# A change to a kernel

A Trainium2 kernel in raw Bass. Each change is traced through the code before it is run; then its result is given, and at the end why.

## The inputs

The reference program's inputs, by name, type and shape:

~~~text
x: float32 [4, 512, 256]
ctx_1024: float32 [4, 512, 256]
fside_Bx16xSxS2_0: float32 [4, 16, 512, 512]
fside_SxS2_0: float32 [512, 512]
mask_Bx1xSxS2_ik1: int32 [4, 1, 512, 512]
mask_BxS2_bf0: bool [4, 512]
L0_xattn_Wq: float32 [256, 256]
L0_xattn_Wk: float32 [256, 256]
L0_xattn_Wv: float32 [256, 256]
L0_xattn_Wo: float32 [256, 256]
L0_ffn_Wq: float32 [256, 256]
L0_ffn_bq: float32 [256]
L0_ffn_Wk: float32 [256, 256]
L0_ffn_bk: float32 [256]
L0_ffn_Wv: float32 [256, 256]
L0_ffn_bv: float32 [256]
L0_ffn_Wo: float32 [256, 256]
L0_ffn_bo: float32 [256]
L0_ffn_router_w: float32 [256, 1]
L0_ffn_router_b: float32 [1]
L0_ffn_W1: float32 [4, 256, 1024]
L0_ffn_b1: float32 [4, 1024]
L0_ffn_W2: float32 [4, 1024, 256]
L0_ffn_b2: float32 [4, 256]
L0_ffn_ln1_g: float32 [256]
L0_ffn_ln1_b: float32 [256]
L0_ffn_ln2_g: float32 [256]
L0_ffn_ln2_b: float32 [256]
L1_xattn_Wq: float32 [256, 256]
L1_xattn_bq: float32 [256]
L1_xattn_Wk: float32 [256, 256]
L1_xattn_bk: float32 [256]
L1_xattn_Wv: float32 [256, 256]
L1_xattn_bv: float32 [256]
L1_xattn_Wo: float32 [256, 256]
L1_xattn_bo: float32 [256]
L1_ffn_gate_w: float32 [256, 16]
L1_ffn_gate_b: float32 [16]
L1_ffn_ew1: float32 [16, 256, 512]
L1_ffn_ew3: float32 [16, 256, 512]
L1_ffn_ew2: float32 [16, 512, 256]
L1_ffn_sw1: float32 [2, 256, 512]
L1_ffn_sw3: float32 [2, 256, 512]
L1_ffn_sw2: float32 [2, 512, 256]
~~~

## The kernel

This version passes the check below. Parts that the changes do not touch are left out, as marked.

~~~python
from contextlib import ExitStack
import concourse.bass as bass
from concourse import mybir
from concourse.alu_op_type import AluOpType as ALU
F32 = mybir.dt.float32
F32R = mybir.dt.float32r
BF16 = mybir.dt.bfloat16
I32 = mybir.dt.int32
U32 = mybir.dt.uint32
ACT = mybir.ActivationFunctionType
AX = mybir.AxisListType.X
P = 128
B, S, D, H = 4, 512, 256, 16
DK = D // H
STRIP = 2 * DK
N = B * S
NT = N // P
ST = S // P
KD = D // P
NBH = B * H
AUX = 4 * DK
GROUP = 4
NG = NBH // GROUP
SHIFT = AUX + 32
BEHIND = 6
# ... lines 26 to 31 stand in the diff
E0, FF0 = 4, 1024
E1, FF1, TOPK = 16, 512, 2
CAP = -(-N * TOPK // E1 * 5 // 4)
NSH = 2
FSH = NSH * FF1
L0_TILES = N // P + E0 - 1
MF = FF0 // P
L0_SLOTS = L0_TILES * P
L1_SLOTS = E1 * CAP
DROP_ROW = L1_SLOTS
# ... lines 42 to 72 stand in the diff
    def __call__(self, ins):
        ins.then_inc(self.sem, 1)
        self.k += 1
        return ins
    def wait(self):
        self.eng.wait_ge(self.sem, self.value())
    def value(self):
        at = self.base + self.k
        return at if self.loop is None else self.loop * self.rate + at
    def enter(self, loop, rate):
        self.base, self.k, self.loop, self.rate = self.base + self.k, 0, loop, rate
    def leave(self, trips):
        assert self.k == self.rate, (self.k, self.rate)
        self.base, self.k, self.loop = self.base + trips * self.rate, 0, None
class Program:
    def __init__(self, nc, t, out):
        self.nc, self.t, self.out, self.ctx = nc, t, out, ExitStack()
        self.n_sem, self.used = 0, []
    def sem(self, name, ctx=None):
        self.n_sem += 1
        self.used.append(self.nc.alloc_semaphore(f"{name}_{self.n_sem}"))
        return self.used[-1]
# ... lines 95 to 98 left out
    def sb(self, name, shape, dt=F32, ctx=None):
        self.n_sem += 1
        return (ctx or self.ctx).enter_context(self.nc.sbuf_tensor(f"{name}_{self.n_sem}", shape, dt))
# ... lines 102 to 104 left out
    def dram(self, name, shape, dt=F32):
        return self.nc.dram_tensor(name, shape, dt, kind="Internal").ap()
# ... lines 107 to 109 left out
        self.zeros = self.sb("zeros", [P, D])
        self.Z = self.sb("Z", [P, NT, D + 1])
# ... lines 112 to 121 left out
        self.s_qk, self.s_c = ([self.sem(n) for _ in range(2)] for n in ("s_qk", "s_c"))
        self.s_f, self.s_m = [self.sem("s_f") for _ in range(4)], self.sem("s_m")
    def load(self, block):
        s_x = [self.sem("s_x") for _ in range(B)]
# ... lines 126 to 131 left out
        def _(eng):
            eng.memset(self.ident[:], 0.0).then_inc(s_c, 1)
            eng.wait_ge(s_c, 1)
            eng.affine_select(out=self.ident[:], in_=self.ident[:], compare_op=ALU.not_equal, fill=1.0,
                              base=0, pattern=[[-1, P]], channel_multiplier=1).then_inc(s_c, 1)
# ... lines 137 to 144 left out
    def normalise(self, block, chain_sem, s_mv, s_rs, s_z, dst, src, ctx, gain=None, shift=None, before=None, ready=None):
# ... lines 146 to 186 left out
    def turn_rows(self, block, ctx, bank, banks, src, nat, featT, before=None, normal=False):
# ... lines 188 to 194 left out
        def tensor(eng, tenant_gone=None):
# ... lines 196 to 222 left out
        self.s_w = self.sem("s_w")
# ... lines 224 to 241 left out
    def project(self, src, nat, qT, kvT, context, q_scale, QS, KS, biased=True, fetch=None, normal=False, mask=None, first=False, ring=None, ahead=None):
        nc = self.nc
        with ExitStack() as ctx:
# ... lines 245 to 253 left out
            s_st = [self.sem("s_st", ctx) for _ in range(4)]
# ... lines 255 to 267 left out
            with nc.Block() as block:
# ... lines 269 to 273 left out
                def _(eng):
# ... lines 275 to 283 left out
                    for n, (x, c, m) in enumerate(jobs):
# ... lines 285 to 294 left out
                        if ahead is not None and n >= N_FIRST_BOTH + 2:
# ... lines 296 to 298 left out
                            at = n - N_FIRST_BOTH - 2
# ... lines 300 to 388 left out
    def load_third(self, eng, QS, KS, q, k, slot, pair, third, sem):
        heads = slice(2 * pair, 2 * pair + 2)
        half = AUX // 2
        if third == 0:
            eng.dma_start(q[0:half, slot].bitcast(F32), QS[heads].rearrange("h d r s -> (d r) h s")).then_inc(sem, 16)
            eng.dma_start(k[0:half, slot].bitcast(F32), KS[heads].rearrange("h d r s -> (d r) h s")).then_inc(sem, 16)
            return
        part = third - 1
        rows = slice(half + part * DK, half + (part + 1) * DK)
        eng.dma_start(q[rows, slot].bitcast(F32), QS[heads][:, :, part].rearrange("h d s -> d h s")).then_inc(sem, 16)
        eng.dma_start(k[rows, slot].bitcast(F32), KS[heads][:, :, 1 - part].rearrange("h d s -> d h s")).then_inc(sem, 16)
    def load_two(self, eng, QS, KS, q, k, slot, pair, sem):
        quarter = AUX // 2
        for j in range(2):
# ... lines 403 to 405 left out
            eng.dma_start(q[low:low + quarter, slot, j, :].bitcast(F32), rows).then_inc(sem, 16)
            eng.dma_start(q[high:high + quarter, slot, j, :].bitcast(F32), rows).then_inc(sem, 16)
            eng.dma_start(k[low:low + quarter, slot, :].bitcast(F32), KS[head].rearrange("d r s -> (d r) s")).then_inc(sem, 16)
            for part in range(2):
                eng.dma_start(k[high + 1 - part:high + quarter:2, slot, :].bitcast(F32), KS[head, :, part]).then_inc(sem, 16)
# ... lines 411 to 416 left out
    def finish_group(self, eng, pB, rec, O, g, s_b, s_r, s_n):
        o = pB.rearrange("p (t h d) -> p t h d", t=ST, h=GROUP)
        b, h = divmod(g * GROUP, H)
        eng.wait_ge(s_b, g + 1)
        need(eng, s_n, g)
        eng.reciprocal(rec[:], o[:, :, :, DK:DK + 1]).then_inc(s_r, 1)
# ... lines 423 to 429 stand in the diff
                q, k = self.q, self.k
            else:
# ... lines 432 to 438 left out
            slots = 2 if mask is not None else 4
# ... lines 440 to 444 left out
            names = ("s_s", "s_x", "s_nm", "s_pad", "s_p", "s_t", "s_ea", "s_ed", "s_o", "s_oc", "s_b", "s_r", "s_n")
            s_s, s_x, s_nm, s_pad, s_p, s_t, s_ea, s_ed, s_o, s_oc, s_b, s_r, s_n = (self.sem(n, ctx) for n in names)
            if mask is not None:
                s_qk, s_f = ahead
            else:
                s_qk, s_f, s_c, s_m = self.s_qk, self.s_f, self.s_c, self.s_m
            per_group = mask is not None
            load = self.load_pair if per_group else self.load_two
            loads = 96 if per_group else 160
# ... lines 454 to 462 stand in the diff
                            of = mask[n * GROUP // H]
                        else:
                            need(eng, s_x, 4 * (n - slots + 1))
                            of = side[n]
                        eng.dma_start(M[:, n % slots], of).then_inc(s_f[n % slots], 16)
                    def load_common(b):
                        need(eng, s_m, H * (b - 1))
                        eng.dma_start(C[:, b % 2], common[b]).then_inc(s_c[b % 2], 16)
# ... lines 471 to 476 stand in the diff
                            load(eng, QS, KS, q, k, pair % 2, pair, s_qk[pair % 2])
                        if not per_group and i + slots < NBH:
                            load_bias(i + slots)
                        if per_group and i % GROUP == 0 and 1 < i // GROUP + 1 < NG:
# ... lines 481 to 488 stand in the diff
                            b = i // H
                            if i % H == 0:
                                eng.wait_ge(s_c[b % 2], 16 * (b // 2 + 1))
                            eng.wait_ge(s_f[slot], 16 * (turn + 1))
                            eng.tensor_tensor(M[:, slot], C[:, b % 2], M[:, slot], ALU.subtract).then_inc(s_m, 1)
                @block.tensor
                def _(eng):
                    def scores(i, qt):
                        pair, j = divmod(i, 2)
                        if j == 0 and qt == 0:
                            eng.wait_ge(s_qk[pair % 2], loads * (pair // 2 + 1))
# ... lines 500 to 505 left out
                        eng.matmul(pS[:, qt % 2, :], of, by, start=True, stop=True).then_inc(s_s, 1)
# ... lines 507 to 516 left out
                    def back(at):
                        g = at // GROUP
                        if g > NG:
                            return
                        eng.wait_ge(s_oc, g)
                        need(eng, s_n, g - 1)
                        for t in range(ST):
                            ins = eng.transpose(pB[:, t * P:(t + 1) * P], OT[:, t * P:(t + 1) * P], self.ident[:])
                        ins.then_inc(s_b, 1)
# ... lines 526 to 604 left out
    def attention_direct(self, QS, KS, O, fetch, ring, XS, s_qk):
        nc = self.nc
        LAG = 6
        with ExitStack() as ctx:
# ... lines 609 to 619 left out
            s_s, s_x, s_pad, s_nt, s_nc, s_t, s_e, s_o, s_oc, s_b, s_r, s_n = (self.sem(n, ctx) for n in names)
# ... lines 621 to 636 left out
            blank = self.sb("blank", [P, L0_SLOTS // P, ROW], ctx=ctx)
            s_id, s_zero = self.sem("s_id", ctx), self.sem("s_zero", ctx)
# ... lines 639 to 697 left out
                    def back(g):
                        eng.wait_ge(s_oc, g)
                        empty("values", g, 0)
                        for qt in range(ST):
                            ins = eng.transpose(bank("values", g, 0)[:, qt * P:(qt + 1) * P], OT[:, qt * P:(qt + 1) * P], self.ident[:])
                        ins.then_inc(s_b, 1)
# ... lines 704 to 765 left out
    def output(self, O, biased, base, dst, z, affine=None, fetch=None):
# ... lines 767 to 773 left out
            py = self.ps("py", [P, 4, 512], ctx)
# ... lines 775 to 882 left out
            oh = self.sb("oh", [P, E0, NT], ctx=ctx)
# ... lines 884 to 1028 left out
        self.w1 = self.sb("w1", [P, 4, KD, FF0], ctx=ctx)
        self.w2 = self.sb("w2", [P, E0, MF, D], ctx=ctx)
# ... lines 1031 to 1041 left out
        t, slot = self.t, i % 4
        e = eng.value_load(tile_expert[0:1, i:i + 1], min_val=0, max_val=E0 - 1)
        one = bass.ds(e, 1)
# ... lines 1045 to 1049 left out
        w1, w2, b1, b2 = self.w1, self.w2, self.b1, self.b2
        with ExitStack() as ctx:
            xs = self.sb("xs", [P, 4, ROW], ctx=ctx)
            xT = self.sb("xT", [P, 2, KD, P], ctx=ctx)
            hT = self.sb("hT", [P, 2, MF, P], ctx=ctx)
            ys = self.sb("ys", [P, 2, D], ctx=ctx)
# ... lines 1056 to 1063 left out
            px = self.ps("px", [P, 2, 512], ctx)
            ph = self.ps("ph", [P, 4, 512], ctx)
            py = self.ps("py", [P, 2, 512], ctx)
            s_x, s_xt, s_h, s_hv, s_ha, s_y, s_yb = (self.sem(n, ctx) for n in ("s_x", "s_xt", "s_h", "s_hv", "s_ha", "s_y", "s_yb"))
            s_ch, s_var, s_dev, s_yo = (self.sem(n, ctx) for n in ("s_ch", "s_var", "s_dev", "s_yo"))
            s_xs = [self.sem("s_xs", ctx) for _ in range(4)]
            s_st = [self.sem("s_st", ctx) for _ in range(2)]
# ... lines 1071 to 1163 left out
                    def up(a, half):
                        need(eng, (s_ha, s_hv)[half], a - 1)
                        for m in range(MF // 2):
                            f = (half * (MF // 2) + m) * P
                            for k in range(KD):
                                ins = eng.matmul(ph[:, a % 2 * 2 + half, m * P:(m + 1) * P], w1[:, a % 4, k, f:f + P], xT[:, a % 2, k, :],
                                                 start=(k == 0), stop=(k == KD - 1))
                        ins.then_inc(s_h, 1)
# ... lines 1172 to 1197 left out
    def queries(self, YS, x, z, zT, q_scale, QS, KS, common, side):
        nc = self.nc
        with ExitStack() as ctx:
# ... lines 1201 to 1212 left out
            s_g = [self.sem("s_g", ctx) for _ in range(B)]
            s_qs = [self.sem("s_qs", ctx) for _ in range(4)]
            NQ = B * KD
            s_zero = self.sem("s_zero", ctx)
            def by_blocks(n):
                return whole[:, n % 2, :].rearrange("c (a q) -> c q a", q=ST)
            with nc.Block() as block:
# ... lines 1220 to 1303 left out
                def _(eng):
# ... lines 1305 to 1311 left out
                    for b in range(B):
# ... lines 1313 to 1329 left out
                        for n in rows:
                            eng.tensor_scalar(z[:, n, :], x[:, n, :], mv[:, n, 0:1], rs[:, n:n + 1], ALU.subtract, ALU.mult).then_inc(s_z, 1)
                    for b in range(B - 3, B):
                        rest(b)
    def route_and_share(self, src, z, zT, w_k, oh, scatter, XS, YS, common_out):
        with ExitStack() as ctx:
            lgG, asG = (self.sb(n, [P, 2, P], ctx=ctx) for n in ("lgG", "asG"))
            pt = self.ps("pt", [P, 2, 512], ctx)
            with self.nc.Block() as block:
                turn_rows, take_rows, s_zT = self.turn_rows(block, ctx, pt, 2, src, z[:, :, 0:D], zT, normal=True)
                @block.scalar
                def _(eng):
                    take_rows(eng)
                choose, turn = self.top2_gate(block, ctx, pt, zT, w_k, oh, lgG, asG)
                counts, s_ix = self.top2_capacity(block, ctx, pt, lgG, asG, oh, scatter)
                shared = self.shared(block, ctx, z, zT, common_out, scatter, s_ix, XS, YS)
                @block.tensor
                def _(eng):
                    def between():
                        if counts:
                            counts.pop(0)(eng)
                    turn_rows(eng)
                    eng.wait_ge(s_zT, KD * B)
                    choose(eng)
                    shared(eng, range(0, 1), lambda: None)
                    counts[:0] = [lambda eng: None] * 3 + [turn]
                    shared(eng, range(1, B), between)
                    while counts:
                        between()
    def top2_gate(self, block, ctx, pt, zT, w_k, oh, lgG, asG):
        nc, t = self.nc, self.t
        G = [P, NT, E1]
# ... lines 1362 to 1368 stand in the diff
        grouped = self.sb("grouped", [P, 2, 2, P], ctx=ctx)
        def per_token(a):
            return a[:].unsqueeze(2).to_broadcast(G)
        def per_expert(a):
            return a[:].unsqueeze(1).to_broadcast(G)
        @block.sync
        def _(eng):
            eng.dma_start(gw[:], t["L1_ffn_gate_w"].rearrange("(k p) e -> p k e", p=P)).then_inc(s_w, 16)
            eng.dma_start(gb[:], t["L1_ffn_gate_b"].partition_broadcast(P)).then_inc(s_w, 16)
# ... lines 1378 to 1381 left out
        def choose(eng):
            eng.wait_ge(s_w, 32)
# ... lines 1384 to 1395 left out
        def _(eng):
            eng.wait_ge(s_d, 1)
            eng.activation(sc[:], tmp[:], ACT.Exp).then_inc(s_e, 1)
        @block.vector
        def _(eng):
# ... lines 1401 to 1430 left out
            do.wait()
            eng.sem_inc(s_as, 1)
# ... lines 1433 to 1435 left out
            do.wait()
        return choose, turn
    def top2_capacity(self, block, ctx, pt, lgG, asG, oh, scatter):
        R = [P, 2 * P]
        G = [P, NT, E1]
        flip = self.sb("flip", R, I32, ctx=ctx)
        hi, lo, t0, t1 = (self.sb(n, R, ctx=ctx) for n in ("hi", "lo", "t0", "t1"))
        thr, cand, bit, cnt, want, gain, first, off = (self.sb(n, [P, 1], ctx=ctx) for n in
                                                       ("thr", "cand", "bit", "cnt", "want", "gain", "first", "off"))
        e_of = self.sb("e_of", [P, 1], I32, ctx=ctx)
# ... lines 1446 to 1452 stand in the diff
        total = pt[:, 0, 2 * P:2 * P + 1]
        @block.gpsimd
        def _(eng):
            do = Chain(eng, s_c)
            do(eng.iota(own[:], pattern=[[N, TOPK], [P, NT]], base=DROP_ROW, channel_multiplier=1,
                        allow_small_or_imprecise_dtypes=True))
            do(eng.iota(e_of[:], pattern=[[0, 1]], base=0, channel_multiplier=1))
            do(eng.memset(before[:], 0.0))
            def near(a, groups):
                do.wait()
                do(eng.affine_select(out=a[:], in_=a[:], compare_op=ALU.not_equal, fill=1.0, base=groups * E1,
                                     pattern=[[-1, P]], channel_multiplier=1))
            for groups in range(1, P // E1):
                near(before, groups)
            do.wait()
# ... lines 1468 to 1471 left out
        def add_up(matrix, n):
            def part(eng):
# ... lines 1474 to 1485 left out
        def _(eng):
# ... lines 1487 to 1541 left out
            zeros = self.zeros[:, 0:2 * P]
# ... lines 1543 to 1549 left out
            eng.sem_inc(s_k, 1)
# ... lines 1551 to 1555 left out
            do.wait()
# ... lines 1557 to 1562 left out
            then(eng.tensor_tensor(idx[:], idx[:], kk[:], ALU.mult))
            then(eng.tensor_tensor(idx[:], idx[:], own[:], ALU.add))
            then(eng.tensor_copy(scatter[:], idx[:]))
            eng.sem_inc(s_ix, 1)
        return parts, s_ix
    def shared(self, block, ctx, z, zT, out, scatter, s_ix, XS, YS):
        t = self.t
        MF = FSH // P
        w1, w3 = (self.sb(n, [P, KD, FSH], ctx=ctx) for n in ("w1", "w3"))
        w2 = self.sb("w2", [P, MF, D], ctx=ctx)
# ... lines 1573 to 1581 stand in the diff
                for k in range(KD):
# ... lines 1583 to 1593 stand in the diff
            else:
                eng.wait_ge(s_last, n - MF * (B - 1))
        def down(eng, c, between):
            for j in range(ST):
                n = c * ST + j
                if j == 0:
                    multiplied(eng, (c + 1) * MF)
                need(eng, s_x, n - 1)
                for m in range(MF):
                    ins = eng.matmul(py[:, n % 2, 0:D], g[:, c % 2, m, j * P:(j + 1) * P], w2[:, m, :],
                                     start=(m == 0), stop=(m == MF - 1))
                    if m == MF // 2:
                        between()
                ins.then_inc(s_y, 1)
                between()
        def tensor(eng, batches, between):
            for c in batches:
                if c == 0:
                    eng.wait_ge(s_w, 80)
                for m in range(MF):
# ... lines 1614 to 1621 left out
                    ins.then_inc(s_h, 1)
# ... lines 1623 to 1628 left out
        def _(eng):
            def take(c):
                for j in range(ST):
                    n = c * ST + j
                    eng.wait_ge(s_y, n + 1)
                    eng.copy(out[:, n, :], py[:, n % 2, 0:D]).then_inc(s_x, 1)
            for c in range(B):
                for m in range(MF):
                    q = c * MF + m
                    eng.wait_ge(s_h, q + 1)
                    multiplied(eng, q - 1)
                    eng.activation(act[:, q % 2, :], p1[:, q % 2, :], ACT.Silu).then_inc(s_a, 1)
                    eng.copy(p3c[:, q % 2, :], p3[:, q % 2, :]).then_inc(s_a, 1)
                if c:
                    take(c - 1)
# ... lines 1644 to 1659 stand in the diff
                    eng.wait_ge(s_a, (q + 1) * 2)
                    need(eng, s_y, (c - 1) * ST)
                    eng.tensor_tensor(g[:, c % 2, m, :], act[:, q % 2, :], p3c[:, q % 2, :], ALU.mult).then_inc(s_g, 1)
            for n in range(NT):
# ... lines 1664 to 1670 stand in the diff
        @block.vector
        def _(eng):
            c = B - 1
            for m in range(MF):
                q = c * MF + m
                eng.wait_ge(s_a, (q + 1) * 2)
# ... lines 1677 to 1809 stand in the diff
            s_g, s_ch = [self.sem("s_g", ctx) for _ in range(4)], self.sem("s_ch", ctx)
            s_b, s_o = self.sem("s_b", ctx), self.sem("s_o", ctx)
            with nc.Block() as block:
                @block.sync
                def _(eng):
                    for b in range(B):
                        for k in range(TOPK):
                            rows = slice(k * N + b * S, k * N + (b + 1) * S)
                            eng.dma_start(y[:, b * ST:(b + 1) * ST, k, :], YS[rows].rearrange("(t p) d -> p t d", p=P)).then_inc(s_g[b], 16)
                    for b in range(B):
                        eng.wait_ge(s_b, b + 1)
                        eng.dma_start(self.out[b].rearrange("(t p) d -> p t d", p=P), x[:, b * ST:(b + 1) * ST, :]).then_inc(s_o, 16)
                    eng.wait_ge(s_o, 16 * B)
# ... lines 1823 to 1830 stand in the diff
                            for n in range(b * ST, (b + 1) * ST):
                                do(eng.scalar_tensor_tensor(out=x[:, n, :], in0=y[:, n, k, :], scalar=w_k[:, k, n:n + 1], in1=x[:, n, :],
                                                            op0=ALU.mult, op1=ALU.add))
                            do.wait()
                        eng.sem_inc(s_b, 1)
def build(nc, t, out):
    p = Program(nc, t, out)
    with p.ctx:
        early = ExitStack()
        p.place(early)
        QS = p.dram("q_stacks", [NBH, DK, 2, S])
        KS = p.dram("k_stacks", [NBH, DK, 2, S])
        Z = p.Z[:, :, 0:D]
# ... lines 1844 to 1846 left out
        p.place_out(middle)
        first_half = ExitStack()
# ... lines 1849 to 1854 stand in the diff
            s_qk, s_f = ([p.sem(n) for _ in range(2)] for n in ("s_qk", "s_f"))
            with ExitStack() as inner:
                zT = p.sb("zT", [P, KD, N], ctx=inner)
                cT = p.sb("cT", [P, KD, N], ctx=inner)
                p.project(p.x, Z, zT, cT, t["ctx_1024"], DK ** -0.5, QS, KS, biased=False, mask=mask, first=True, ahead=(p.q, p.k, s_qk, s_f),
                          fetch=lambda eng: p.load_weights(eng, t["L0_xattn_Wq"], t["L0_xattn_Wk"], t["L0_xattn_Wv"], None, None, None))
# ... lines 1861 to 1867 stand in the diff
            xx = p.sb("xx", [P, NT, D + 1], ctx=ctx)
            O = xx[:, :, 0:D]
            rw = p.sb("rw", [P, D], ctx=ctx)
            rb = p.sb("rb", [P, 1], ctx=ctx)
            slot = p.sb("slot", [P, NT], U32, ctx=ctx)
            tile_expert = p.sb("tile_expert", [P, L0_TILES], I32, ctx=ctx)
            XS = p.dram("top1_in", [L0_SLOTS, ROW])
            YS = p.dram("top1_out", [N + L0_SLOTS, D])
            with ExitStack() as inner:
                ring = [p.sb(n, [P, RING, 2, S], F32R, ctx=inner) for n in ("rq", "rk")]
                s_qk = [p.sem("s_qk") for _ in range(RING)]
# ... lines 1879 to 1883 left out
                p.s_w = p.sem("s_w")
                s_rw = p.sem("s_rw")
                def fetch(eng, pair):
# ... lines 1887 to 1898 left out
            with ExitStack() as inner:
                p.expert_rows(inner)
                with ExitStack() as deep:
                    cT = p.sb("cT", [P, KD, N], ctx=deep)
                    p.s_ctx = [p.sem("s_ctx") for _ in range(B)]
                    def fetch(eng):
# ... lines 1905 to 1913 left out
        with ExitStack() as ctx:
            side = t["fside_Bx16xSxS2_0"].rearrange("b h (p t) k -> (b h) p t k", p=P)
            p.place_side(ctx)
            with ExitStack() as inner:
                zT = p.sb("zT", [P, KD, N], ctx=inner)
                p.queries(YS, p.x, Z, zT, -DK ** -0.5 / 2, QS, KS, common, side)
            p.attention_turned(QS, KS, Z, lambda eng: p.load_out(eng, g["Wo"], g["bo"]), common=common, side=side)
            p.output(Z, True, p.x, p.x, Z)
        middle.close()
        early.close()
        with ExitStack() as ctx:
            w_k = p.sb("w_k", [P, TOPK, NT], ctx=ctx)
# ... lines 1926 to 1938 stand in the diff
    import numpy as np
# ... lines 1940 to 1958 left out
~~~

## The check

Each version is built for the chip and then run in the instruction-level simulator with its race detector on. The run must end, and the outputs must be finite and agree with the reference within bounds. A version can fail by a data race, a semaphore race, a deadlock, NaN or inf, wrong values, a read of memory that it has not written, or a refusal by the build. The simulator fills memory that was never written with NaN and refuses most reads of bytes that still belong to an earlier tile.

## Change 1, to the kernel above

~~~diff
--- before.py
+++ after.py
@@ -26,6 +26,7 @@
 RING = 5
 N_FIRST_BOTH = 8
 FILL = 192
+BLANK = 4
 EPS = 1e-5
 LOWEST = -3.0e38
 HIGHEST = 3.0e38
@@ -42,31 +43,9 @@
 L1_ROWS = DROP_ROW + TOPK * N
 ROW = D + 1
 CAP_TILES = [(s, min(P, CAP - s)) for s in range(0, CAP, P)]
-class Step:
-    def __init__(self, i, half, odd, quarter, slot):
-        self.i, self.half, self.odd, self.quarter, self.slot = i, half, odd, quarter, slot
-    def back(self, n):
-        return Step(self.i - n, self.half + (self.odd - n) // 2, (self.odd - n) % 2,
-                    self.quarter + (self.slot - n) // 4, (self.slot - n) % 4)
-def steps(eng, step, trips, behind=2, body=4):
-    assert trips % body == 0 and body % 4 == 0
-    def plain(i):
-        step(Step(i, i // 2, i % 2, i // 4, i % 4))
-    for i in range(body):
-        plain(i)
-    with eng.Fori(1, trips // body) as v:
-        for j in range(body):
-            step(Step(v * body + j, v * (body // 2) + j // 2, j % 2, v * (body // 4) + j // 4, j % 4))
-    for i in range(trips, trips + behind):
-        plain(i)
 def need(eng, sem, value):
     if not isinstance(value, int) or value > 0:
         eng.wait_ge(sem, value)
-def unfused(eng, spare, i):
-    if not isinstance(i, int):
-        eng.sem_inc(spare, 1)
-def inside(i, trips):
-    return not isinstance(i, int) or 0 <= i < trips
 class Chain:
     def __init__(self, eng, sem):
         self.eng, self.sem, self.base, self.k, self.loop, self.rate = eng, sem, 0, 0, None, 0
@@ -423,7 +402,7 @@
         eng.wait_ge(s_r, g + 1)
         eng.tensor_tensor(O[:, b * ST:(b + 1) * ST, h * DK:(h + GROUP) * DK].rearrange("p t (h d) -> p t h d", d=DK),
                           o[:, :, :, 0:DK], rec[:].to_broadcast([P, ST, GROUP, DK]), ALU.mult).then_inc(s_n, 1)
-    def attention_turned(self, QS, KS, O, fetch, mask=None, common=None, side=None, ahead=None):
+    def attention_turned(self, QS, KS, O, fetch, mask=None, common=None, side=None, ahead=None, rows=None):
         nc = self.nc
         with ExitStack() as ctx:
             if mask is not None:
@@ -454,9 +433,25 @@
             def bias_of(i):
                 n = i // GROUP if per_group else i
                 return n % slots, n // slots
+            if rows is not None:
+                XS, YS = rows
+                blank = self.sb("blank", [P, 2, BLANK, ROW], ctx=ctx)
+                s_id, s_yz = (self.sem(n, ctx) for n in ("s_id", "s_yz"))
+                s_bl = [self.sem("s_bl", ctx) for _ in range(2)]
+                chunks = L1_SLOTS // P // BLANK
             with nc.Block() as block:
                 @block.sync
                 def _(eng):
+                    def write_blank(i):
+                        c, at = divmod(i - 6, 4)
+                        if at == 0 and 0 <= c < chunks:
+                            eng.wait_ge(s_id, c + 3)
+                            eng.dma_start(XS[0:L1_SLOTS].rearrange("(p r) d -> p r d", p=P)[:, c * BLANK:(c + 1) * BLANK],
+                                          blank[:, c % 2]).then_inc(s_bl[c % 2], 16)
+                        c, at = divmod(i - 4, 2)
+                        if at == 0 and 0 <= c < TOPK * N // P // 2:
+                            eng.dma_start(YS[c * 2 * P:(c + 1) * 2 * P].rearrange("(p r) d -> p r d", p=P),
+                                          self.zeros[:, 0:D].unsqueeze(1).to_broadcast([P, 2, D])).then_inc(s_yz, 16)
                     def load_bias(n):
                         if per_group:
                             need(eng, s_x, 4 * GROUP * (n - slots + 1))
@@ -471,6 +466,8 @@
                     for i in range(NBH):
                         if i == NBH // 2:
                             fetch(eng)
+                        if rows is not None:
+                            write_blank(i)
                         if i % 2 == 1 and i + 3 < NBH:
                             pair = (i + 3) // 2
                             need(eng, s_s, 8 * (pair - 1))
@@ -481,8 +478,19 @@
                             load_bias(i // GROUP + 1)
                         if not per_group and i % H == H // 2 and i // H + 1 < B:
                             load_common(i // H + 1)
+                    if rows is not None:
+                        for s in s_bl:
+                            eng.wait_ge(s, 16 * chunks // 2)
+                        eng.wait_ge(s_yz, 16 * (TOPK * N // P // 2))
                 @block.gpsimd
                 def _(eng):
+                    if rows is not None:
+                        for half in range(2):
+                            eng.memset(blank[:, half, :, 0:D], 0.0).then_inc(s_id, 1)
+                        for c in range(chunks):
+                            need(eng, s_bl[c % 2], 16 * (c // 2))
+                            eng.iota(blank[:, c % 2, :, D:ROW].bitcast(I32), pattern=[[1, BLANK], [0, 1]], base=TOPK * N + c * BLANK,
+                                     channel_multiplier=L1_SLOTS // P).then_inc(s_id, 1)
                     if not per_group:
                         for i in range(4, NBH):
                             slot, turn = bias_of(i)
@@ -1362,7 +1370,7 @@
         gw = self.sb("gw", [P, KD, E1], ctx=ctx)
         gb = self.sb("gb", [P, E1], ctx=ctx)
         rev = self.sb("rev", [P, E1], ctx=ctx)
-        lg, sc, tmp = (self.sb(n, G, ctx=ctx) for n in ("lg", "sc", "tmp"))
+        lg, sc, tmp = self.per_choice = [self.sb(n, G, ctx=ctx) for n in ("lg", "sc", "tmp")]
         m = self.sb("m", [P, NT], ctx=ctx)
         s_w, s_c, s_l, s_ch, s_d, s_e, s_as, s_t = (self.sem(n, ctx) for n in
                                                    ("s_w", "s_c", "s_l", "s_ch", "s_d", "s_e", "s_as", "s_t"))
@@ -1446,7 +1454,7 @@
         same = self.sb("same", [P, P], ctx=ctx)
         before = self.sb("before", [P, P], ctx=ctx)
         own = self.sb("own", [P, TOPK, NT], ctx=ctx)
-        pos, kept, tmp = (self.sb(n, G, ctx=ctx) for n in ("pos", "kept", "tmp"))
+        pos, kept, tmp = self.per_choice
         pk, kk, idx = (self.sb(n, [P, TOPK, NT], ctx=ctx) for n in ("pk", "kk", "idx"))
         s_c, s_ch, s_k, s_t, s_q, s_r, s_ix = (self.sem(n, ctx) for n in ("s_c", "s_ch", "s_k", "s_t", "s_q", "s_r", "s_ix"))
         BITS = 16
@@ -1573,9 +1581,8 @@
         act, p3c = (self.sb(n, [P, 2, S], ctx=ctx) for n in ("act", "p3c"))
         g = self.sb("g", [P, 2, MF, S], ctx=ctx)
         p1, p3, py = (self.ps(n, [P, 2, 512], ctx) for n in ("p1", "p3", "py"))
-        s_w, s_h, s_a, s_g, s_y, s_x, s_zero = (self.sem(n, ctx) for n in ("s_w", "s_h", "s_a", "s_g", "s_y", "s_x", "s_zero"))
-        s_s, s_id, s_id2, s_last = (self.sem(n, ctx) for n in ("s_s", "s_id", "s_id2", "s_last"))
-        blank = self.sb("blank", [P, L1_SLOTS // P, ROW], ctx=ctx)
+        s_w, s_h, s_a, s_g, s_y, s_x = (self.sem(n, ctx) for n in ("s_w", "s_h", "s_a", "s_g", "s_y", "s_x"))
+        s_s, s_id2, s_last = (self.sem(n, ctx) for n in ("s_s", "s_id2", "s_last"))
         @block.sync
         def _(eng):
             for w, src in ((w1, t["L1_ffn_sw1"]), (w3, t["L1_ffn_sw3"])):
@@ -1583,11 +1590,11 @@
                     eng.dma_start(w[:, k].rearrange("p (s f) -> p s f", s=NSH),
                                   src[:, k * P:(k + 1) * P, :].rearrange("s p f -> p s f")).then_inc(s_w, 16)
             eng.dma_start(w2[:], t["L1_ffn_sw2"].rearrange("s (m p) d -> p (s m) d", p=P)).then_inc(s_w, 16)
-            eng.wait_ge(s_id, 3)
-            eng.dma_start(XS[0:L1_SLOTS].rearrange("(p r) d -> p r d", p=P), blank[:]).then_inc(s_zero, 16)
-            eng.dma_start(YS[0:TOPK * N].rearrange("(p r) d -> p r d", p=P),
-                          self.zeros[:, 0:D].unsqueeze(1).to_broadcast([P, TOPK * N // P, D])).then_inc(s_zero, 16)
-            eng.wait_ge(s_zero, 32)
+            for i in range(4):
+                self.load_expert_weights(eng, i)
+            eng.wait_ge(s_s, 16 * NT * TOPK)
+            for i in range(4):
+                self.load_expert_rows(eng, XS, i)
         def multiplied(eng, n):
             if n <= MF * (B - 1):
                 need(eng, s_g, n)
@@ -1644,16 +1651,13 @@
             take(B - 1)
         def dispatch(eng, k, n):
             if k == 0 and n == 0:
+                eng.wait_ge(s_id2, 1)
                 eng.wait_ge(s_ix, 1)
-                eng.wait_ge(s_zero, 32)
             eng.indirect_dma_start(out=XS, out_offset=bass.IndirectOffsetOnAxis(ap=scatter[:, k, n:n + 1], axis=0),
                                    in_=z[:, n, :], in_offset=None).then_inc(s_s, 16)
         @block.gpsimd
         def _(eng):
-            eng.iota(z[:, :, D:ROW].bitcast(I32), pattern=[[P, NT], [0, 1]], base=0, channel_multiplier=1).then_inc(s_id, 1)
-            eng.memset(blank[:, :, 0:D], 0.0).then_inc(s_id, 1)
-            eng.iota(blank[:, :, D:ROW].bitcast(I32), pattern=[[1, L1_SLOTS // P], [0, 1]], base=TOPK * N,
-                     channel_multiplier=L1_SLOTS // P).then_inc(s_id, 1)
+            eng.iota(z[:, :, D:ROW].bitcast(I32), pattern=[[P, NT], [0, 1]], base=0, channel_multiplier=1).then_inc(s_id2, 1)
             for c in range(B - 1):
                 for m in range(MF):
                     q = c * MF + m
@@ -1664,7 +1668,7 @@
                 dispatch(eng, 0, n)
             eng.wait_ge(s_s, 16 * NT)
             eng.iota(z[:, :, D:ROW].bitcast(I32), pattern=[[P, NT], [0, 1]], base=N, channel_multiplier=1).then_inc(s_id2, 1)
-            eng.wait_ge(s_id2, 1)
+            eng.wait_ge(s_id2, 2)
             for n in range(NT):
                 dispatch(eng, 1, n)
             eng.wait_ge(s_s, 16 * NT * TOPK)
@@ -1677,133 +1681,163 @@
                 need(eng, s_y, (c - 1) * ST)
                 eng.tensor_tensor(g[:, c % 2, m, :], act[:, q % 2, :], p3c[:, q % 2, :], ALU.mult).then_inc(s_last, 1)
         return tensor
-    def experts(self, XS, YS):
-        nc, t = self.nc, self.t
+    def place_experts(self, ctx):
         MF = FF1 // P
-        NTL = len(CAP_TILES)
+        self.ew1, self.ew3 = (self.sb(n, [P, 4, KD, FF1], ctx=ctx) for n in ("w1", "w3"))
+        self.ew2 = self.sb("w2", [P, 4, MF, D], ctx=ctx)
+        self.xs = self.sb("xs", [P, 4, len(CAP_TILES), ROW], ctx=ctx)
+        self.third_id = self.sb("third_id", [P, 2, 2], ctx=ctx)
+        self.s_ew = [self.sem("s_ew") for _ in range(4)]
+    def load_expert_weights(self, eng, i):
+        slot = i % 4
+        for w, src in ((self.ew1, "L1_ffn_ew1"), (self.ew3, "L1_ffn_ew3"), (self.ew2, "L1_ffn_ew2")):
+            eng.dma_start(w[:, slot], self.t[src][i].rearrange("(k p) f -> p k f", p=P)).then_inc(self.s_ew[slot], 16)
+    def load_expert_rows(self, eng, XS, i):
+        slot, (s3, n3) = i % 4, CAP_TILES[-1]
+        for j, (s, rows) in enumerate(CAP_TILES):
+            eng.dma_start(self.xs[0:rows, slot, j, :], XS[i * CAP + s:i * CAP + s + rows, :]).then_inc(self.s_ew[slot], 16)
+        eng.dma_start(self.third_id[i % 2 * n3:i % 2 * n3 + n3, i // 2 % 2, :], XS[i * CAP + s3:i * CAP + s3 + n3, D - 1:ROW]).then_inc(self.s_ew[slot], 16)
+    def experts(self, XS, YS, common, x):
+        nc = self.nc
+        MF = FF1 // P
+        assert [n for _, n in CAP_TILES] == [P, P, P // 2]
+        THIRD = CAP_TILES[-1][0]
         with ExitStack() as ctx:
-            w1, w3 = (self.sb(n, [P, 4, KD, FF1], ctx=ctx) for n in ("w1", "w3"))
-            w2 = self.sb("w2", [P, 4, MF, D], ctx=ctx)
-            xs = self.sb("xs", [P, 4, NTL, ROW], ctx=ctx)
+            w1, w3, w2, xs, third_id = self.ew1, self.ew3, self.ew2, self.xs, self.third_id
             xT = self.sb("xT", [P, 2, KD, CAP], ctx=ctx)
             act = self.sb("act", [P, 2, CAP], ctx=ctx)
-            g = self.sb("g", [P, 2, MF, CAP], ctx=ctx)
-            ys = self.sb("ys", [P, 2, NTL, D], ctx=ctx)
+            g = self.sb("g", [P, 3, MF, CAP], ctx=ctx)
+            ys = self.sb("ys", [P, 2, 2, D], ctx=ctx)
+            y3 = self.sb("y3", [P, 2, D], ctx=ctx)
             px = self.ps("px", [P, KD, 512], ctx)
             p1 = self.ps("p1", [P, 2, 512], ctx)
             p3 = self.ps("p3", [P, 2, 512], ctx)
             py = self.ps("py", [P, 2, 512], ctx)
             s_x, s_xt, s_h, s_a, s_g, s_y, s_yb = (self.sem(n, ctx) for n in ("s_x", "s_xt", "s_h", "s_a", "s_g", "s_y", "s_yb"))
-            s_w = [self.sem("s_w", ctx) for _ in range(4)]
+            s_w = self.s_ew
             s_st = [self.sem("s_st", ctx) for _ in range(2)]
-            LOADS = (3 + NTL) * 16
+            s_st3 = self.sem("s_st3", ctx)
+            LOADS = (3 + len(CAP_TILES) + 1) * 16
+            def first_tile(i):
+                return i // 2 * 5 + i % 2 * 2
+            def tiles(i):
+                return [first_tile(i) + j for j in range(2 + i % 2)]
             with nc.Block() as block:
                 @block.sync
                 def _(eng):
-                    def step(at):
-                        i, u, par = at.i, at.half, at.odd
-                        if not inside(i, E1):
-                            return
-                        need(eng, s_y, (i - 3) * NTL)
-                        if i >= 4:
-                            eng.wait_ge(s_st[at.odd], (at.half - 1) * 16 * NTL)
-                        one = bass.ds(i, 1)
-                        for w, src in ((w1, "L1_ffn_ew1"), (w3, "L1_ffn_ew3"), (w2, "L1_ffn_ew2")):
-                            eng.dma_start(w[:, at.slot], t[src][one].rearrange("o (k p) f -> p (o k) f", p=P)).then_inc(s_w[at.slot], 16)
-                        for j, (s, rows) in enumerate(CAP_TILES):
-                            eng.dma_start(xs[0:rows, at.slot, j, :], XS[bass.ds(i * CAP + s, rows), :]).then_inc(s_w[at.slot], 16)
-                    for i in range(E1):
-                        step(Step(i, i // 2, i % 2, i // 4, i % 4))
+                    for i in range(4, E1):
+                        eng.wait_ge(s_y, 5 * ((i - 4) // 2 + 1))
+                        self.load_expert_weights(eng, i)
+                        eng.wait_ge(s_st[i % 2], 32 * (i // 2 - 1))
+                        eng.wait_ge(s_st3, 16 * (i // 2 - 1))
+                        self.load_expert_rows(eng, XS, i)
                 @block.tensor
                 def _(eng):
-                    def up(at, m):
-                        i = at.i
+                    def up(i, m):
                         need(eng, s_g, i * MF + m - 1)
                         for w, bank in ((w1, p1), (w3, p3)):
                             for k in range(KD):
-                                ins = eng.matmul(bank[:, m % 2, 0:CAP], w[:, at.slot, k, m * P:(m + 1) * P], xT[:, at.odd, k, :],
+                                ins = eng.matmul(bank[:, m % 2, 0:CAP], w[:, i % 4, k, m * P:(m + 1) * P], xT[:, i % 2, k, :],
                                                  start=(k == 0), stop=(k == KD - 1))
                         ins.then_inc(s_h, 1)
-                    def step(at):
-                        i = at.i
-                        a, b = at.back(1), at.back(2)
-                        if inside(a.i, E1):
-                            eng.wait_ge(s_xt, (a.i + 1) * KD)
+                    def down(i):
+                        eng.wait_ge(s_g, (i + 1) * MF)
+                        for j in range(2):
+                            n = first_tile(i) + j
+                            need(eng, s_yb, n - 1)
+                            for m in range(MF):
+                                ins = eng.matmul(py[:, n % 2, 0:D], g[:, i % 3, m, j * P:(j + 1) * P], w2[:, i % 4, m, :],
+                                                 start=(m == 0), stop=(m == MF - 1))
+                            ins.then_inc(s_y, 1)
+                        if i % 2 == 1:
+                            n = first_tile(i) + 2
+                            need(eng, s_yb, n - 1)
+                            for m in range(MF):
+                                for part, e in enumerate((i - 1, i)):
+                                    ins = eng.matmul(py[part * (P // 2):(part + 1) * (P // 2), n % 2, 0:D], g[:, e % 3, m, THIRD:CAP],
+                                                     w2[:, e % 4, m, :], start=(m == 0), stop=(m == MF - 1))
+                            ins.then_inc(s_y, 1)
+                    for i in range(E1 + 2):
+                        a, b = i - 1, i - 2
+                        if 0 <= a < E1:
+                            eng.wait_ge(s_xt, (a + 1) * KD)
                             up(a, 0)
-                        if inside(b.i, E1):
-                            eng.wait_ge(s_g, (b.i + 1) * MF)
-                            for j, (s, rows) in enumerate(CAP_TILES):
-                                need(eng, s_yb, b.i * NTL + j - 1)
-                                for m in range(MF):
-                                    ins = eng.matmul(py[0:rows, (b.odd + j) % 2, 0:D], g[:, b.odd, m, s:s + rows], w2[:, b.slot, m, :],
-                                                     start=(m == 0), stop=(m == MF - 1))
-                                ins.then_inc(s_y, 1)
-                        if inside(a.i, E1):
+                        if b >= 0:
+                            down(b)
+                        if 0 <= a < E1:
                             for m in range(1, MF - 1):
                                 up(a, m)
-                        if inside(i, E1):
-                            eng.wait_ge(s_w[at.slot], (at.quarter + 1) * LOADS)
+                        if i < E1:
+                            eng.wait_ge(s_w[i % 4], (i // 4 + 1) * LOADS)
                             need(eng, s_xt, i * KD)
                             for k in range(KD):
                                 for j, (s, rows) in enumerate(CAP_TILES):
-                                    ins = eng.transpose(px[:, k, s:s + rows], xs[0:rows, at.slot, j, k * P:(k + 1) * P],
+                                    ins = eng.transpose(px[:, k, s:s + rows], xs[0:rows, i % 4, j, k * P:(k + 1) * P],
                                                         self.ident[0:rows, 0:rows])
                                 ins.then_inc(s_x, 1)
-                        if inside(a.i, E1):
+                        if 0 <= a < E1:
                             up(a, MF - 1)
-                    steps(eng, step, E1)
                 @block.scalar
                 def _(eng):
                     def gate(a, m):
-                        if inside(a.i, E1):
-                            eng.wait_ge(s_h, a.i * MF + m + 1)
-                            need(eng, s_g, a.i * MF + m - 1)
+                        if 0 <= a < E1:
+                            eng.wait_ge(s_h, a * MF + m + 1)
+                            need(eng, s_g, a * MF + m - 1)
                             eng.activation(act[:, m % 2, :], p1[:, m % 2, 0:CAP], ACT.Silu).then_inc(s_a, 1)
-                    def step(at):
-                        i, par = at.i, at.odd
-                        a, b = at.back(1), at.back(2)
+                    for i in range(E1 + 1):
+                        a = i - 1
                         for m in range(MF - 1):
                             gate(a, m)
-                        if inside(i, E1):
+                        if i < E1:
                             for k in range(KD):
                                 eng.wait_ge(s_x, i * KD + k + 1)
                                 if k == 0:
                                     need(eng, s_h, (i - 1) * MF)
-                                eng.copy(xT[:, par, k, :], px[:, k, 0:CAP]).then_inc(s_xt, 1)
+                                eng.copy(xT[:, i % 2, k, :], px[:, k, 0:CAP]).then_inc(s_xt, 1)
                         gate(a, MF - 1)
-                    steps(eng, step, E1, behind=1)
                 @block.gpsimd
                 def _(eng):
+                    def scatter(ids, rows, sem):
+                        eng.indirect_dma_start(out=YS, out_offset=bass.IndirectOffsetOnAxis(ap=ids.bitcast(U32), axis=0),
+                                               in_=rows, in_offset=None).then_inc(sem, 16)
                     for i in range(E1):
-                        for j, (s, rows) in enumerate(CAP_TILES):
-                            eng.wait_ge(s_yb, i * NTL + j + 1)
-                            eng.indirect_dma_start(out=YS, out_offset=bass.IndirectOffsetOnAxis(ap=xs[0:rows, i % 4, j, D:ROW].bitcast(U32), axis=0),
-                                                   in_=ys[0:rows, i % 2, j, :], in_offset=None).then_inc(s_st[i % 2], 16)
+                        for j, n in enumerate(tiles(i)):
+                            eng.wait_ge(s_yb, n + 1)
+                            if j < 2:
+                                scatter(xs[:, i % 4, j, D:ROW], ys[:, i % 2, j, :], s_st[i % 2])
+                            else:
+                                scatter(third_id[:, i // 2 % 2, 1:2], y3[:, i // 2 % 2, :], s_st3)
                     for s in s_st:
-                        eng.wait_ge(s, 16 * NTL * E1 // 2)
+                        eng.wait_ge(s, 32 * (E1 // 2))
+                    eng.wait_ge(s_st3, 16 * (E1 // 2))
                 @block.vector
                 def _(eng):
-                    def gated(i, par, m):
+                    def gated(i, m):
                         eng.wait_ge(s_a, i * MF + m + 1)
-                        if m == 0:
-                            need(eng, s_y, (i - 1) * NTL)
-                        eng.tensor_tensor(g[:, par, m, :], act[:, m % 2, :], p3[:, m % 2, 0:CAP], ALU.mult).then_inc(s_g, 1)
-                    def step(at):
-                        i, par = at.i, at.odd
-                        if inside(i, E1):
-                            gated(i, par, 0)
+                        if m == 0 and i >= 3:
+                            eng.wait_ge(s_y, 5 * ((i - 3) // 2 + 1))
+                        eng.tensor_tensor(g[:, i % 3, m, :], act[:, m % 2, :], p3[:, m % 2, 0:CAP], ALU.mult).then_inc(s_g, 1)
+                    for i in range(E1 + 1):
+                        if i < E1:
+                            gated(i, 0)
                         a = i - 1
-                        if inside(a, E1):
-                            if not isinstance(a, int) or a >= 2:
-                                eng.wait_ge(s_st[1 - par], (at.half if par else at.half - 1) * 16 * NTL)
-                            for j, (s, rows) in enumerate(CAP_TILES):
-                                eng.wait_ge(s_y, a * NTL + j + 1)
-                                eng.tensor_copy(ys[0:rows, 1 - par, j, :], py[0:rows, (1 - par + j) % 2, 0:D]).then_inc(s_yb, 1)
-                        if inside(i, E1):
+                        if a >= 0:
+                            if a >= 2:
+                                eng.wait_ge(s_st[a % 2], 32 * (a // 2))
+                            for j, n in enumerate(tiles(a)):
+                                eng.wait_ge(s_y, n + 1)
+                                if j == 2:
+                                    need(eng, s_st3, 16 * (a // 2 - 1))
+                                to = ys[:, a % 2, j, :] if j < 2 else y3[:, a // 2 % 2, :]
+                                eng.tensor_copy(to, py[:, n % 2, 0:D]).then_inc(s_yb, 1)
+                        if i < E1:
                             for m in range(1, MF):
-                                gated(i, par, m)
-                    steps(eng, step, E1, behind=1)
-    def combine_top2(self, w_k, YS, common, x):
+                                gated(i, m)
+                            if 4 <= i < 4 + B:
+                                rows = slice((i - 4) * ST, (i - 3) * ST)
+                                eng.scalar_tensor_tensor(out=x[:, rows, :], in0=common[:, rows, :], scalar=1.0 / NSH, in1=x[:, rows, :],
+                                                         op0=ALU.mult, op1=ALU.add)
+    def combine_top2(self, w_k, YS, x):
         nc = self.nc
         with ExitStack() as ctx:
             y = self.sb("y", [P, NT, TOPK, D], ctx=ctx)
@@ -1823,8 +1857,6 @@
                 @block.vector
                 def _(eng):
                     do = Chain(eng, s_ch)
-                    do(eng.scalar_tensor_tensor(out=x[:], in0=common[:], scalar=1.0 / NSH, in1=x[:], op0=ALU.mult, op1=ALU.add))
-                    do.wait()
                     for b in range(B):
                         eng.wait_ge(s_g[b], 16 * TOPK)
                         for k in range(TOPK):
@@ -1849,6 +1881,8 @@
         p.place_keys_weights(first_half)
         grow, shift = (p.sb(n, [P, D], ctx=first_half) for n in ("grow", "shift"))
         common = p.dram("common", [B, P, ST, S])
+        XS2 = p.dram("top2_in", [L1_ROWS, ROW])
+        YS2 = p.dram("top2_out", [TOPK * N + L1_SLOTS, D])
         with ExitStack() as ctx:
             p.place_ring(ctx)
             mask = p.dram("mask", [B, P, ST, S], BF16)
@@ -1861,7 +1895,7 @@
             def fetch(eng):
                 p.load_out(eng, t["L0_xattn_Wo"], None)
                 p.load_weights(eng, f["Wq"], f["Wk"], f["Wv"], f["bq"], f["bk"], f["bv"])
-            p.attention_turned(QS, KS, Z, fetch, mask=mask, ahead=(s_qk, s_f))
+            p.attention_turned(QS, KS, Z, fetch, mask=mask, ahead=(s_qk, s_f), rows=(XS2, YS2))
             p.output(Z, False, p.x, p.x, Z, fetch=lambda eng: eng.wait_ge(p.s_w, 16 * 6))
         p.recycle()
         with ExitStack() as ctx:
@@ -1926,13 +1960,12 @@
             oh = p.sb("oh", [P, TOPK, NT, E1], ctx=ctx)
             scatter = p.sb("scatter", [P, TOPK, NT], U32, ctx=ctx)
             common = p.sb("common", [P, NT, D], ctx=ctx)
-            XS = p.dram("top2_in", [L1_ROWS, ROW])
-            YS = p.dram("top2_out", [TOPK * N + L1_SLOTS, D])
+            p.place_experts(ctx)
             with ExitStack() as inner:
                 zT = p.sb("zT", [P, KD, N], ctx=inner)
-                p.route_and_share(p.x, p.Z, zT, w_k, oh, scatter, XS, YS, common)
-            p.experts(XS, YS)
-            p.combine_top2(w_k, YS, common, p.x)
+                p.route_and_share(p.x, p.Z, zT, w_k, oh, scatter, XS2, YS2, common)
+            p.experts(XS2, YS2, common, p.x)
+            p.combine_top2(w_k, YS2, p.x)
 _TRANSPOSED = ("L0_xattn_Wq", "L0_xattn_Wk", "L0_xattn_Wv", "L0_xattn_Wo", "L1_xattn_Wq", "L1_xattn_Wk", "L1_xattn_Wv",
                "L1_xattn_Wo", "ctx_1024")
 def kernel(**inputs):
~~~

### Trace

1. Hunks in order.
   - `BLANK = 4` is added. `Step`, `steps`, `unfused` and `inside` are removed.
   - `attention_turned` gains `rows`, `blank` [P,2,4,257], `s_id`, `s_yz` and two `s_bl`. Sync blanks `XS` and `YS` in pieces; gpsimd fills `blank`.
   - The gate's `lg, sc, tmp` become `per_choice`, reused as `pos, kept, tmp`.
   - `shared` loses its blank and `s_zero`, and sync prefetches experts 0 to 3. The id iotas use `s_id2` at 1, then 2.
   - `experts` is rewritten: persistent `ew1/ew3/ew2/xs/third_id/s_ew`, three `g` slots, and third tiles of two experts paired in one `py` bank with `y3` and `s_st3`.
   - The `common` add moves from `combine_top2` into `experts`. The DRAM tensors move earlier.

2. Constants. `CAP` is 320, `L1_SLOTS` 5120, rows per partition 40, `chunks` 10. `CAP_TILES` is (0,128), (128,128), (256,64), so the assert holds.

3. Blank writer. Chunk c goes out at i = 6+4c, from 6 to 42, all under 64. It waits `s_id >= c + 3`, that is two memsets and c+1 iotas. Could iota 2 overwrite half 0 during chunk 0's DMA? `need(eng, s_bl[c % 2], 16 * (c // 2))` holds it at 16. Chunk 2 is issued only after iota 2, so only chunk 0 can supply that 16. The middle chunk 5 waits for `s_id` 8, and its iota for `s_bl[1]` 32. The last, chunk 9, waits for 12. Each half gets five DMAs, and the end wait is 80.

4. Are the blank ids right? Row p·40 + 4c + r receives 4096 + 4c + r + 40p, which is 4096 plus its own row. They are distinct and inside `YS2`, which has 9216 rows. Zeroing runs c = 0..15 at i = 4..34, covers rows 0 to 4095, and its final wait is 256. The write of `zeros` is not printed; its reads at the old place used the same buffer.

5. Removed waits. `s_zero >= 32` guarded scatter over blanking. Blanking now ends on sync inside a block much earlier, by the `s_bl` and `s_yz` waits. `s_id` also covered the first z iota; `eng.wait_ge(s_id2, 1)` in `dispatch` now covers it. The second iota follows `s_s >= 256` and is followed by `wait_ge(s_id2, 2)`.

6. Does `per_choice` reuse lose live data? `sc` is written by scalar from `tmp`, in the gate. The gate closes its chain before capacity's vector stream, which follows on the same queue. The capacity lines writing `pos` and `kept` are left out; no printed line reads gate values of `lg` or `sc` afterwards.

7. Space while routing, bytes per partition.
   - ident 512, zeros 1024, Z 16448, x 16384: 34368.
   - w_k, oh, scatter, common: 128+2048+128+16384 = 18688, running 53056.
   - Experts: 32768+16384+12336+16 = 61504, running 114560.
   - zT 16384 and lgG/asG 2048: 132992.
   - Gate: 128+64+64+3072+64+2048 = 5440, to 138432.
   - Capacity: 1024+4096+32+4+1024+128+384 = 6692, to 145124.
   - Shared: 16384+8192+8192+32768 = 65536, to 210660.

   The Trainium skill's SBUF page gives about 208 KiB usable, leaving about 2,200 for `turn_rows` scratch, padding and unprinted constants. The total fits as printed, narrowly; the unprinted part cannot be summed. In the first attention, growth is 8224 and that total cannot be formed.

8. Prefetch. Weights go to slots 0 to 3; rows wait `s_s >= 512`, all 32 scatters. Each expert adds 3+3+1 DMAs, 112, equal to `LOADS`. Expert 4's use of slot 0 waits `s_y >= 5`, after tensor has passed its first wait on `s_w[0]`, so increments do not mix.

9. Tile numbers. `first_tile`: 0→0, 1→2, 2→5, 3→7; odd experts have three tiles. Total 40. Tile n uses bank n%2 after `s_yb >= n-1`, which means tile n-2 was copied.

10. Slot reuse. `g` has three slots: i=3 reuses expert 0's after `s_y >= 5`, including paired tile 4; i=5 reuses expert 2's after 10; i=15 reuses expert 12's after 35. Sync i=4 waits `s_y` 5, `s_st[0]` 32 and `s_st3` 16, freeing weights, xs ids and `third_id` slot 0. At i=15 it waits 30, 192 and 96.

11. Can `s_st3 >= 16` be met by pair 1 while pair 0 is in flight, given two `y3` slots on one semaphore? Pair 1's scatter follows `down(3)`, at tensor i=5. Tensor i=4 first waits `s_w[0] >= 224`, needing load 4, which sync issues after `s_st3 >= 16`. Only pair 0 can meet it. The same chain holds for pair 6 through load 14 at 96. After pair 7, only the total of 128 is awaited. For `s_st`, vector's `wait_ge(s_st[a % 2], 32 * (a // 2))` precedes the copies that release the next scatters.

12. Deadlock question at i=3 and 4. Tensor issues `up(2,0)`, then `down(1)`. Tiles 2, 3, 4 need `s_yb` 1, 2, 3. Vector does `gated(2,0)`, then copies tiles 2 to 4, so each need is met. Load 4 needs only `down(1)` and those scatters, before tensor's i=4 wait. For i=6, `s_y` 10 comes from `down(3)` at i=5. At the end, i=17 runs `down(15)` with no load pending.

13. The paired bank. Two accumulation groups interleave over m in one bank, outputs on partitions 0:64 and 64:128. The skill's PSUM page makes the zero region bank times quadrants written, and groups in different quadrants independent. So the second `start` does not clear the first's bits. Each output starts at a 64 boundary with 64 columns, a legal column position. Vector copies all 128 partitions after `s_y` on the last matmul; matmuls complete in program order.

14. Paired scatter ids. `third_id` halves at partitions 0 and 64 are counted in each expert's `LOADS`, which tensor awaits before producing the tile. Ids differ, so no destination repeats.

15. Moved `common` add. It runs at i=4..7, four row groups covering 16 tiles, and has no increment. Could `combine_top2` read x early? Many later signalled vector instructions, the `s_g` chain and the block's end stand between. `common` was finished in an earlier block.

16. Removed helpers: no printed remaining line calls them; unseen lines cannot be checked.

17. Weighing. No printed ordering, index or count fails. The riskiest new access is the paired third tile with `y3` and `third_id`, closed by sync's `wait_ge(s_st3, 16 * (i // 2 - 1))` together with tensor's `s_w` wait. The narrow SBUF total is the residual risk. The forecast is a pass.

Verdict before the run: it passes the check (chance of passing: 85 in 100).

### Result

The version passed the check. It also gave the right result on a Trainium2 chip.

## Why change 1 passed

A near version failed with a semaphore race:

~~~text
SemaphoreRace: SP (I-656) increments semaphore 151:s_bl_92 from 16 to 32 and is not ordered after Pool (I-901)'s wait for it >= 16, which can be met by SP (I-636) (incremented it to 16) and also by this update: on hardware the wait may pass after either.
~~~

From that version to this one:

~~~diff
--- before.py
+++ after.py
@@ -437,5 +437,6 @@
                 XS, YS = rows
                 blank = self.sb("blank", [P, 2, BLANK, ROW], ctx=ctx)
-                s_id, s_bl, s_yz = (self.sem(n, ctx) for n in ("s_id", "s_bl", "s_yz"))
+                s_id, s_yz = (self.sem(n, ctx) for n in ("s_id", "s_yz"))
+                s_bl = [self.sem("s_bl", ctx) for _ in range(2)]
                 chunks = L1_SLOTS // P // BLANK
             with nc.Block() as block:
@@ -447,5 +448,5 @@
                             eng.wait_ge(s_id, c + 3)
                             eng.dma_start(XS[0:L1_SLOTS].rearrange("(p r) d -> p r d", p=P)[:, c * BLANK:(c + 1) * BLANK],
-                                          blank[:, c % 2]).then_inc(s_bl, 16)
+                                          blank[:, c % 2]).then_inc(s_bl[c % 2], 16)
                         c, at = divmod(i - 4, 2)
                         if at == 0 and 0 <= c < TOPK * N // P // 2:
@@ -479,5 +480,6 @@
                             load_common(i // H + 1)
                     if rows is not None:
-                        eng.wait_ge(s_bl, 16 * chunks)
+                        for s in s_bl:
+                            eng.wait_ge(s, 16 * chunks // 2)
                         eng.wait_ge(s_yz, 16 * (TOPK * N // P // 2))
                 @block.gpsimd
@@ -487,5 +489,5 @@
                             eng.memset(blank[:, half, :, 0:D], 0.0).then_inc(s_id, 1)
                         for c in range(chunks):
-                            need(eng, s_bl, 16 * (c - 1))
+                            need(eng, s_bl[c % 2], 16 * (c // 2))
                             eng.iota(blank[:, c % 2, :, D:ROW].bitcast(I32), pattern=[[1, BLANK], [0, 1]], base=TOPK * N + c * BLANK,
                                      channel_multiplier=L1_SLOTS // P).then_inc(s_id, 1)
~~~

The easiest place to break was the two-half `blank` buffer: Pool's iota for chunk c rewrites the half that chunk c-2's DMA reads. Its guard is `need(eng, s_bl[c % 2], 16 * (c // 2))`, with one semaphore per half.

For c=2 it waits for 16 on `s_bl[0]`. Sync issues chunk 2 only after `eng.wait_ge(s_id, c + 3)`, that is 5, which needs iota 2, which comes after this wait on Pool. Only chunk 0 can supply the 16. For c=9 the value is 64, from chunks 1, 3, 5 and 7.

The near version had one `s_bl` and `need(eng, s_bl, 16 * (c - 1))`. Only c=2 gives the 16 in the message, so I-901's wait is iota 2's, I-636 is chunk 0 and I-656 is chunk 1. Chunk 1 needs only `s_id` 4, reached by iota 1, so nothing puts its increment after the wait or after chunk 0's increment.

The deciding rule is in the message: another update, ordered neither after the wait nor after the increment that the wait counted, can meet it. The Trainium skill's DMA page gives the chip's reason: engines finish independently, so two DMAs in flight can fill one count between them, and each in-flight slot needs its own semaphore. The near version on a chip: not run. The kernel before wrote its `blank` once, with no refill to guard. This version also gave the right result on a chip.

The trace in hindsight. The forecast was right. Step 3 decided it: it asked whether iota 2 could overwrite half 0 and closed that with `s_id`, since chunk 2 can follow only iota 2. It did not name chunk 1 as the increment that the split keeps away.

The byte total of 210660, the 112 per load, the 40 tiles and the `s_st3` values of 16, 96 and 128 all hold.

Step 6 rested partly on left-out capacity lines, step 7 on unprinted scratch and constants, and step 16 on unseen callers. The pass settles that the build fits and finds every helper it calls, and that reusing `per_choice` gives right values on this test.

To carry over. When a one-time fill becomes a double-buffered one, check for each refill wait whether the other half's DMA can increment the same semaphore without being ordered after that wait or after the increments it counts; a semaphore per half, with each next DMA issued only after the refill, closes it.
